# Reordering of start-up work across TensorE, ScalarE and VectorE, an early Sqrt warm-up, and a reordered VectorE tail for the last group

A Trainium2 kernel in raw Bass, reviewed for correctness before it was run.

## The reference

~~~python
import numpy as np
import jax
import jax.numpy as jnp
def _softmax(x, axis=-1):
    return jax.nn.softmax(x, axis=axis)
def _gelu(x):
    return jax.nn.gelu(x, approximate=True)
def _silu(x):
    return jax.nn.silu(x)
def _sigmoid(x):
    return jax.nn.sigmoid(x)
def _layernorm(x, axis=-1, eps=1e-05):
    m = jnp.mean(x, axis=axis, keepdims=True)
    v = jnp.var(x, axis=axis, keepdims=True)
    return (x - m) / jnp.sqrt(v + eps)
def _scatter_add(tgt, idx, src, axis=0):
    return tgt.at[idx].add(src)
def _segment_sum(src, seg, n):
    return jax.ops.segment_sum(src, seg, n)
kernel_name = 'mk_dlrm_tower_d1_rec_r8_28bdd8'
def setup_inputs(seed: int=0):
    np.random.seed(seed)
    _w = jnp.asarray
    def _rec_inputs():
        import jax
        import jax.numpy as jnp
        _tk = jax.random.key(seed)
        ids = jnp.stack([jax.random.randint(jax.random.fold_in(_tk, 200 + f), (512,), 0, v, jnp.int32) for f, v in enumerate([1250, 12500, 12500, 1250, 12500, 1250, 1250, 1000, 1250, 1250, 1000, 1250, 1250, 1000, 1000, 125000, 125000, 1000, 12500, 1250, 1250, 1000, 125000, 12500, 12500, 1000])], axis=1)
        tbl_0 = 0.05 * jax.random.normal(jax.random.fold_in(_tk, 500 + 0), (1250, 64), jnp.float32)
        tbl_1 = 0.05 * jax.random.normal(jax.random.fold_in(_tk, 500 + 1), (12500, 64), jnp.float32)
        tbl_2 = 0.05 * jax.random.normal(jax.random.fold_in(_tk, 500 + 2), (12500, 64), jnp.float32)
        tbl_3 = 0.05 * jax.random.normal(jax.random.fold_in(_tk, 500 + 3), (1250, 64), jnp.float32)
        tbl_4 = 0.05 * jax.random.normal(jax.random.fold_in(_tk, 500 + 4), (12500, 64), jnp.float32)
        tbl_5 = 0.05 * jax.random.normal(jax.random.fold_in(_tk, 500 + 5), (1250, 64), jnp.float32)
        tbl_6 = 0.05 * jax.random.normal(jax.random.fold_in(_tk, 500 + 6), (1250, 64), jnp.float32)
        tbl_7 = 0.05 * jax.random.normal(jax.random.fold_in(_tk, 500 + 7), (1000, 64), jnp.float32)
        tbl_8 = 0.05 * jax.random.normal(jax.random.fold_in(_tk, 500 + 8), (1250, 64), jnp.float32)
        tbl_9 = 0.05 * jax.random.normal(jax.random.fold_in(_tk, 500 + 9), (1250, 64), jnp.float32)
        tbl_10 = 0.05 * jax.random.normal(jax.random.fold_in(_tk, 500 + 10), (1000, 64), jnp.float32)
        tbl_11 = 0.05 * jax.random.normal(jax.random.fold_in(_tk, 500 + 11), (1250, 64), jnp.float32)
        tbl_12 = 0.05 * jax.random.normal(jax.random.fold_in(_tk, 500 + 12), (1250, 64), jnp.float32)
        tbl_13 = 0.05 * jax.random.normal(jax.random.fold_in(_tk, 500 + 13), (1000, 64), jnp.float32)
        tbl_14 = 0.05 * jax.random.normal(jax.random.fold_in(_tk, 500 + 14), (1000, 64), jnp.float32)
        tbl_15 = 0.05 * jax.random.normal(jax.random.fold_in(_tk, 500 + 15), (125000, 64), jnp.float32)
        tbl_16 = 0.05 * jax.random.normal(jax.random.fold_in(_tk, 500 + 16), (125000, 64), jnp.float32)
        tbl_17 = 0.05 * jax.random.normal(jax.random.fold_in(_tk, 500 + 17), (1000, 64), jnp.float32)
        tbl_18 = 0.05 * jax.random.normal(jax.random.fold_in(_tk, 500 + 18), (12500, 64), jnp.float32)
        tbl_19 = 0.05 * jax.random.normal(jax.random.fold_in(_tk, 500 + 19), (1250, 64), jnp.float32)
        tbl_20 = 0.05 * jax.random.normal(jax.random.fold_in(_tk, 500 + 20), (1250, 64), jnp.float32)
        tbl_21 = 0.05 * jax.random.normal(jax.random.fold_in(_tk, 500 + 21), (1000, 64), jnp.float32)
        tbl_22 = 0.05 * jax.random.normal(jax.random.fold_in(_tk, 500 + 22), (125000, 64), jnp.float32)
        tbl_23 = 0.05 * jax.random.normal(jax.random.fold_in(_tk, 500 + 23), (12500, 64), jnp.float32)
        tbl_24 = 0.05 * jax.random.normal(jax.random.fold_in(_tk, 500 + 24), (12500, 64), jnp.float32)
        tbl_25 = 0.05 * jax.random.normal(jax.random.fold_in(_tk, 500 + 25), (1000, 64), jnp.float32)
        _rk = jax.random.fold_in(_tk, 7)
        r_dense_t = 7.22013e-05 + 1.00017 * jax.random.normal(jax.random.fold_in(_rk, 101), (512, 256), jnp.float32)
        W_top1 = 0.0360844 * jax.random.normal(jax.random.fold_in(_tk, 801), (768, 512), jnp.float32)
        W_top2 = 0.0441942 * jax.random.normal(jax.random.fold_in(_tk, 802), (512, 256), jnp.float32)
        W_top3 = 0.0625 * jax.random.normal(jax.random.fold_in(_tk, 803), (256, 1), jnp.float32)
        b_top1 = jnp.zeros((512,), jnp.float32)
        b_top2 = jnp.zeros((256,), jnp.float32)
        return (r_dense_t, ids, tbl_0, tbl_1, tbl_2, tbl_3, tbl_4, tbl_5, tbl_6, tbl_7, tbl_8, tbl_9, tbl_10, tbl_11, tbl_12, tbl_13, tbl_14, tbl_15, tbl_16, tbl_17, tbl_18, tbl_19, tbl_20, tbl_21, tbl_22, tbl_23, tbl_24, tbl_25, W_top1, b_top1, W_top2, b_top2, W_top3)
    r_dense_t, ids, tbl_0, tbl_1, tbl_2, tbl_3, tbl_4, tbl_5, tbl_6, tbl_7, tbl_8, tbl_9, tbl_10, tbl_11, tbl_12, tbl_13, tbl_14, tbl_15, tbl_16, tbl_17, tbl_18, tbl_19, tbl_20, tbl_21, tbl_22, tbl_23, tbl_24, tbl_25, W_top1, b_top1, W_top2, b_top2, W_top3 = _rec_inputs()
    def _L0_rec_setup():
        import jax, jax.numpy as jnp
        import numpy as np
        EPS = 1e-05
        NI = 33
        TRIL_I, TRIL_J = np.tril_indices(NI, k=-1)
        def layer_norm(x, g, b):
            m = jnp.mean(x, axis=-1, keepdims=True)
            v = jnp.mean(jnp.square(x - m), axis=-1, keepdims=True)
            return (x - m) * jax.lax.rsqrt(v + EPS) * g + b
        key = jax.random.key(seed)
        ks = jax.random.split(key, 8)
        B, D_DENSE, N_SP, D_SP = (4096, 256, 26, 64)
        E, PROJ, MAXD, NFLAT = (128, 32, 512, 528)
        dense_t = jax.random.normal(ks[0], (B, D_DENSE), dtype=jnp.float32)
        sparse_t = jax.random.normal(ks[1], (B, N_SP, D_SP), dtype=jnp.float32)
        Wd = jax.random.normal(ks[2], (E, D_DENSE), dtype=jnp.float32) / np.sqrt(D_DENSE)
        Ws = jax.random.normal(ks[3], (E, D_SP), dtype=jnp.float32) / np.sqrt(D_SP)
        Wsi = jax.random.normal(ks[4], (PROJ, N_SP), dtype=jnp.float32) / np.sqrt(N_SP)
        Wl = jax.random.normal(ks[5], (MAXD, NFLAT), dtype=jnp.float32) / np.sqrt(NFLAT)
        gd = jnp.ones((E,), jnp.float32)
        bd = jnp.zeros((E,), jnp.float32)
        gs = jnp.ones((E,), jnp.float32)
        bs = jnp.zeros((E,), jnp.float32)
        gsi = jnp.ones((PROJ,), jnp.float32)
        bsi = jnp.zeros((PROJ,), jnp.float32)
        gl = jnp.ones((MAXD,), jnp.float32)
        bl = jnp.zeros((MAXD,), jnp.float32)
        return {'dense_t': dense_t, 'sparse_t': sparse_t, 'Wd': Wd, 'gd': gd, 'bd': bd, 'Ws': Ws, 'gs': gs, 'bs': bs, 'Wsi': Wsi, 'gsi': gsi, 'bsi': bsi, 'Wl': Wl, 'gl': gl, 'bl': bl, 'dims_in_use': 384}
    _L0_rec_all = _L0_rec_setup()
    _L0_rec_in = {k: v for k, v in _L0_rec_all.items() if k in ('Wd', 'gd', 'bd', 'Ws', 'gs', 'bs', 'Wsi', 'gsi', 'bsi', 'Wl', 'gl', 'bl')}
    del _L0_rec_all
    return {'r_dense_t': r_dense_t, 'ids': ids, 'tbl_0': tbl_0, 'tbl_1': tbl_1, 'tbl_2': tbl_2, 'tbl_3': tbl_3, 'tbl_4': tbl_4, 'tbl_5': tbl_5, 'tbl_6': tbl_6, 'tbl_7': tbl_7, 'tbl_8': tbl_8, 'tbl_9': tbl_9, 'tbl_10': tbl_10, 'tbl_11': tbl_11, 'tbl_12': tbl_12, 'tbl_13': tbl_13, 'tbl_14': tbl_14, 'tbl_15': tbl_15, 'tbl_16': tbl_16, 'tbl_17': tbl_17, 'tbl_18': tbl_18, 'tbl_19': tbl_19, 'tbl_20': tbl_20, 'tbl_21': tbl_21, 'tbl_22': tbl_22, 'tbl_23': tbl_23, 'tbl_24': tbl_24, 'tbl_25': tbl_25, 'W_top1': W_top1, 'b_top1': b_top1, 'W_top2': W_top2, 'b_top2': b_top2, 'W_top3': W_top3, 'L0_rec_Wd': _L0_rec_in['Wd'], 'L0_rec_gd': _L0_rec_in['gd'], 'L0_rec_bd': _L0_rec_in['bd'], 'L0_rec_Ws': _L0_rec_in['Ws'], 'L0_rec_gs': _L0_rec_in['gs'], 'L0_rec_bs': _L0_rec_in['bs'], 'L0_rec_Wsi': _L0_rec_in['Wsi'], 'L0_rec_gsi': _L0_rec_in['gsi'], 'L0_rec_bsi': _L0_rec_in['bsi'], 'L0_rec_Wl': _L0_rec_in['Wl'], 'L0_rec_gl': _L0_rec_in['gl'], 'L0_rec_bl': _L0_rec_in['bl']}
def reference(r_dense_t, ids, tbl_0, tbl_1, tbl_2, tbl_3, tbl_4, tbl_5, tbl_6, tbl_7, tbl_8, tbl_9, tbl_10, tbl_11, tbl_12, tbl_13, tbl_14, tbl_15, tbl_16, tbl_17, tbl_18, tbl_19, tbl_20, tbl_21, tbl_22, tbl_23, tbl_24, tbl_25, W_top1, b_top1, W_top2, b_top2, W_top3, L0_rec_Wd, L0_rec_gd, L0_rec_bd, L0_rec_Ws, L0_rec_gs, L0_rec_bs, L0_rec_Wsi, L0_rec_gsi, L0_rec_bsi, L0_rec_Wl, L0_rec_gl, L0_rec_bl):
    import jax
    import jax.numpy as jnp
    def _L0_rec_ref(dense_t, sparse_t, Wd, gd, bd, Ws, gs, bs, Wsi, gsi, bsi, Wl, gl, bl, dims_in_use):
        import jax, jax.numpy as jnp
        import numpy as np
        EPS = 1e-05
        NI = 33
        TRIL_I, TRIL_J = np.tril_indices(NI, k=-1)
        def layer_norm(x, g, b):
            m = jnp.mean(x, axis=-1, keepdims=True)
            v = jnp.mean(jnp.square(x - m), axis=-1, keepdims=True)
            return (x - m) * jax.lax.rsqrt(v + EPS) * g + b
        x = layer_norm(dense_t @ Wd.T, gd, bd)
        y = layer_norm(jnp.einsum('bnd,ed->bne', sparse_t, Ws), gs, bs)
        y = jnp.einsum('bne,pn->bep', y, Wsi)
        y = layer_norm(y, gsi, bsi)
        y = jnp.swapaxes(y, 1, 2)
        T = jnp.concatenate([x[:, None, :], y], axis=1)
        Z = jnp.einsum('bnd,bmd->bnm', T, T)
        Zflat = Z[:, TRIL_I, TRIL_J]
        out = layer_norm(Zflat @ Wl.T, gl, bl)
        maxd = out.shape[-1]
        mask = (jnp.arange(maxd) < dims_in_use).astype(out.dtype)
        return out * mask
    e = jnp.stack([tbl_0[ids[:, 0]], tbl_1[ids[:, 1]], tbl_2[ids[:, 2]], tbl_3[ids[:, 3]], tbl_4[ids[:, 4]], tbl_5[ids[:, 5]], tbl_6[ids[:, 6]], tbl_7[ids[:, 7]], tbl_8[ids[:, 8]], tbl_9[ids[:, 9]], tbl_10[ids[:, 10]], tbl_11[ids[:, 11]], tbl_12[ids[:, 12]], tbl_13[ids[:, 13]], tbl_14[ids[:, 14]], tbl_15[ids[:, 15]], tbl_16[ids[:, 16]], tbl_17[ids[:, 17]], tbl_18[ids[:, 18]], tbl_19[ids[:, 19]], tbl_20[ids[:, 20]], tbl_21[ids[:, 21]], tbl_22[ids[:, 22]], tbl_23[ids[:, 23]], tbl_24[ids[:, 24]], tbl_25[ids[:, 25]]], axis=1)
    z = _L0_rec_ref(r_dense_t, e, L0_rec_Wd, L0_rec_gd, L0_rec_bd, L0_rec_Ws, L0_rec_gs, L0_rec_bs, L0_rec_Wsi, L0_rec_gsi, L0_rec_bsi, L0_rec_Wl, L0_rec_gl, L0_rec_bl, 384)
    z = z.reshape(z.shape[0], -1)
    h = jnp.concatenate([z, r_dense_t], axis=1)
    h = jnp.maximum(h @ W_top1 + b_top1, 0.0)
    h = jnp.maximum(h @ W_top2 + b_top2, 0.0)
    y = h @ W_top3
    return y
_drawn_inputs = setup_inputs
def setup_inputs(seed=0):
    import zlib
    import numpy as np
    out = dict(_drawn_inputs(seed))
    spreads = {'b_top1': (0.0, 0.1),
     'b_top2': (0.0, 0.1),
     'L0_rec_gd': (1.0, 0.6),
     'L0_rec_bd': (0.0, 0.8),
     'L0_rec_gs': (1.0, 0.6),
     'L0_rec_bs': (0.0, 0.1),
     'L0_rec_gsi': (1.0, 0.2),
     'L0_rec_bsi': (0.0, 0.1),
     'L0_rec_gl': (1.0, 0.2),
     'L0_rec_bl': (0.0, 0.1)}
    factors = {}
    for name, (base, spread) in spreads.items():
        noise = np.random.default_rng([zlib.crc32(name.encode()), seed]).standard_normal(out[name].shape)
        drawn = base * np.exp(spread * noise) if base else spread * noise
        out[name] = jnp.asarray(drawn.astype(out[name].dtype))
    for name, factor in factors.items():
        out[name] = (out[name] * factor).astype(out[name].dtype)
    return out
~~~

## The kernel before

This version passed the check below.

Parts that the change does not touch are left out, as marked.

~~~python
from contextlib import ExitStack
import numpy as np
import concourse.bass as bass
from concourse import mybir
ALU = mybir.AluOpType
ACT = mybir.ActivationFunctionType
AX_X = mybir.AxisListType.X
F32 = mybir.dt.float32
BF16 = mybir.dt.bfloat16
I32 = mybir.dt.int32
P = 128
EPS = 1e-5
B = 512
NF = 26
D = 64
E = 128
PR = 32
DENSE = 256
OUT = 512
KEPT = 384
H1 = 512
H2 = 256
GROUP = 128
NG = B // GROUP
TILES = GROUP * NF // P
PAIRS = TILES // 2
HALF = TILES // 2
QS = 16
QUARTERS = GROUP // QS
BLOCKS = QUARTERS // 2
QUAD = 4 * D
ITEMS = 2 * PR + 3
SLOTS = QS // 4
NB = GROUP // 4
KC = PR // 8
ROW_ONE, ROW_S, ROW_XS = 32, 64, 96
ROWS_X = ROW_XS + 1
def span(k):
    return P * k // NF, (P * k + P - 1) // NF
SPANS = [span(k)[1] - span(k)[0] + 1 for k in range(HALF)]
AT = [sum(SPANS[:k]) for k in range(HALF)]
NSPAN = sum(SPANS)
# ... lines 43 to 50 left out
LAST_PAIR = [(QS * NF * (c + 1) - 1) // P for c in range(BLOCKS)]
FIRST_PAIR = [QS * NF * c // P for c in range(BLOCKS)]
STEPS = NG * PAIRS
QUADS = STEPS // 2
QUADS_AHEAD = 3
TICKS = 4
END = 130
# ... lines 58 to 69 left out
STACKING = 16 * 2 * 4
COPIED = 2 * 4
ACT_PARTS = [(1, 1), (1, 2), (1, 3), (3, 2), (3, 3)]
POOL_PARTS = [(2, 0), (2, 1), (2, 2), (2, 3)]
DVE_PARTS = [(a, r) for a in range(4) for r in range(4) if (a, r) not in ACT_PARTS + POOL_PARTS]
EARLY = NB // 2
NTU, NPC = 2, 2
# ... lines 77 to 79 left out
def dlrm_tower(nc, t):
    ctx = ExitStack()
    with ctx:
        def sb(name, shape, dt=F32):
            return ctx.enter_context(nc.sbuf_tensor(name, shape, dt))
        def pb(name, shape):
            return ctx.enter_context(nc.psum_tensor(name, shape, F32))
        def sem(name):
            return ctx.enter_context(nc.semaphore(name))
# ... lines 89 to 103 left out
        T = sb("T", [P, GROUP // 2, ITEMS])
# ... lines 105 to 166 left out
        ones = sb("ones", [P, P])
        eps = sb("eps", [P, 1])
        warm = sb("warm", [P, 1])
        TU = [pb(f"tu{i}", [P, 512]) for i in range(NTU)]
        PC = [pb(f"pc{i}", [P, QS, PR]) for i in range(NPC)]
        PY = [pb(f"py{i}", [P, QS, PR]) for i in range(2)]
        PZ = pb("pz", [P, 512])
        PZv = PZ[:, 0:SLOTS * ITEMS].rearrange("p (b c) -> p c b", c=ITEMS)
        PF = pb("pf", [P, 512])
# ... lines 176 to 182 left out
        gathered = [sem(f"gathered{pair}") for pair in range(STEPS)]
        consts_ready = sem("consts_ready")
        t_done = sem("t_done")
        wc_done = sem("wc_done")
# ... lines 187 to 291 left out
        def _(pool):
            pool.memset(eps[:, :], EPS).then_inc(consts_ready, 1)
            pool.memset(ones[:, :], 1.0).then_inc(consts_ready, 1)
            pool.memset(mbd[:, :], 0.0).then_inc(consts_ready, 1)
            pool.wait_ge(l_ids, 16)
            def gather(pairs):
# ... lines 298 to 310 left out
            gather(range(6))
            pool.memset(T[:, :, ITEMS - 1:ITEMS], 1.0).then_inc(consts_ready, 1)
            pool.memset(fold[:, :, :], 0.0).then_inc(consts_ready, 1)
            pool.memset(foldx[:, :], 0.0).then_inc(consts_ready, 1)
            for i in range(2):
                pool.memset(zx[i][:, :, :], 0.0).then_inc(consts_ready, 1)
            pool.wait_ge(consts_ready, 8)
            for i in range(2):
                pool.memset(zx[i][ROW_ONE:ROW_ONE + 1, :, :], 1.0).then_inc(consts_ready, 1)
            gather(range(6, STEPS))
            last = NG - 1
# ... lines 322 to 331 left out
        def _(pe):
# ... lines 333 to 418 left out
                mm.then_inc(m1_done, 1)
            def mlp1_dense(g, m):
                for c in (3, 4):
                    pe.matmul(layer1(g, m), w1[:, c, P * m:P * m + P], denseT[:, c - 3, GROUP * g:GROUP * (g + 1)],
                              start=(c == 3), stop=False)
            def mlp1_rest(g, c):
                pe.wait_ge(zT_odd if c % 2 else zT_even, c // 2 + 1)
                for m in range(H1 // P):
                    mm = pe.matmul(layer1(g, m), w1[:, c, P * m:P * m + P], zT[:, c, :], start=False, stop=(c == 2))
                    if c == 2:
                        mm.then_inc(m1_done, 1)
            def mlp2(g):
                if g < NG - 1:
                    pe.wait_ge(h1_ready, (g + 1) * (H1 // P))
                    for m in range(H2 // P):
                        for c in range(H1 // P):
                            mm = pe.matmul(layer2(g, m), w2[:, c, P * m:P * m + P], h1[:, c, :],
                                           start=(c == 0), stop=(c == H1 // P - 1))
                else:
                    pe.wait_ge(y_ready, g)
                    for c in range(H1 // P):
                        pe.wait_ge(h1_odd if c % 2 else h1_even, c // 2 + 1)
                        for m in range(H2 // P):
                            mm = pe.matmul(layer2(g, m), w2[:, c, P * m:P * m + P], h1[:, c, :],
                                           start=(c == 0), stop=(c == H1 // P - 1))
                mm.then_inc(m2_done, 1)
            def mlp3(g):
                if g < NG - 1:
                    pe.wait_ge(h2_ready, g + 1)
                else:
                    pe.wait_ge(h2_even, 1)
                    pe.wait_ge(h2_odd, 1)
                for c in range(H2 // P):
                    mm = pe.matmul(layer3(g), w3[:, c:c + 1], h2[:, c, :],
                                   start=(c == 0), stop=(c == H2 // P - 1))
                mm.then_inc(m3_done, 1)
            def bias_sums():
                pe.wait_ge(consts_ready, 2)
                pe.wait_ge(wsi_ready, 1)
                pe.matmul(PZ[:, 0:PR], ones[0:NF, :], wsi_rows[0:NF, 0, :], start=True, stop=True).then_inc(sc_done, 1)
            def spread_matrix():
                pe.wait_ge(l_proj, 16)
                pe.wait_ge(wsT_ready, 1)
                pe.transpose(TU[1][:, 0:P], wsT, ident).then_inc(wc_done, 1)
                pe.wait_ge(wc_ready, 1)
                pe.matmul(TU[1][:, P:2 * P], wc[:, :], wc[:, :], start=True, stop=True).then_inc(m_done, 1)
            def x_projected():
                pe.wait_ge(wd_ready, 1)
                pe.wait_ge(l_dense, 32)
                for g in range(NG):
                    for c in range(DENSE // P):
                        mm = pe.matmul(PF[:, E * g:E * g + E], denseT[:, c, GROUP * g:GROUP * (g + 1)], wdT[:, c, :],
                                       start=(c == 0), stop=(c == DENSE // P - 1))
                mm.then_inc(x_done, 1)
            def x_transposes():
                pe.wait_ge(x_rows_ready, 1)
                for g in range(NG):
                    mm = pe.transpose(PF[:, GROUP * g:GROUP * (g + 1)], x_rows[:, g, :], ident)
                mm.then_inc(xt_done, 1)
            def x_sums():
                pe.wait_ge(xT_ready, 1)
                pe.matmul(PF[0:1, :], ones[:, 0:1], xT[:, :], start=True, stop=True).then_inc(xs_done, 1)
            def folded_weights():
                pe.wait_ge(fold_ready, 1)
                pe.wait_ge(xs_ready, 1)
                for k in range(KC):
                    pe.matmul(PF[0:ROWS_X, :], fold[:, k, :], wl[:, k, :], start=(k == 0), stop=False)
                pe.matmul(PF[0:ROWS_X, :], foldx[:, :], wlx[:, :], start=False, stop=True).then_inc(w5_done, 1)
            spread_matrix()
            bias_sums()
            x_projected()
            x_transposes()
            transposes(0)
            spread_products(0)
            transposes(1)
            spread_products(1)
            for tick in range(END):
                for m in blocks_at(tick, 19):
                    gram_products(m, 1)
                for step in pairs_at(tick, 0):
                    combine(step)
                for g in groups_at(tick, 36, NG - 3):
                    flat_layer(g, 2)
                for g in groups_at(tick, 75, NG - 3):
                    mlp2(g)
                for g in groups_at(tick, 63, NG - 3):
                    mlp1(g, 1)
                if tick == 23:
                    folded_weights()
                for g in groups_at(tick, 69, NG - 3):
                    mlp1(g, 2)
                for g in groups_at(tick, 53, NG - 3):
                    z_transposes(g)
                for i in quads_at(tick, -16):
                    transposes(i)
                for g in groups_at(tick, 40, NG - 3):
                    flat_layer(g, 3)
                for g in groups_at(tick, 58, NG - 3):
                    mlp1(g, 0)
                for g in groups_at(tick, 32, NG - 3):
                    flat_layer(g, 1)
                for m in blocks_at(tick, 15):
                    gram_products(m, 0)
                for g in groups_at(tick, 69, NG - 3):
                    mlp1(g, 3)
                for g in groups_at(tick, 48, NG - 3):
                    flat_layer(g, 4)
                for g in groups_at(tick, 31, NG - 3):
                    flat_layer(g, 0)
                for m in blocks_at(tick, 3):
                    project(m)
                if tick == 11:
                    x_sums()
                for i in quads_at(tick, -12):
                    spread_products(i)
            last = NG - 1
            end = BLOCKS * NG - 1
            gram_products(end - 7, 0)
            mlp3(0)
            project(end - 6)
            spread_products(QUADS - 8)
            gram_products(end - 7, 1)
            transposes(QUADS - 7)
            combine(STEPS - 19)
            flat_layer(1, 0)
            combine(STEPS - 18)
            flat_layer(1, 1)
            flat_layer(1, 2)
            combine(STEPS - 17)
            flat_layer(1, 3)
            spread_products(QUADS - 7)
            transposes(QUADS - 6)
            gram_products(end - 6, 0)
            project(end - 5)
            flat_layer(1, 4)
            combine(STEPS - 16)
            combine(STEPS - 15)
            combine(STEPS - 14)
            transposes(QUADS - 5)
            gram_products(end - 6, 1)
            spread_products(QUADS - 6)
            project(end - 4)
            combine(STEPS - 13)
            z_transposes(1)
            gram_products(end - 5, 0)
            spread_products(QUADS - 5)
# ... lines 565 to 629 left out
        def _(act):
# ... lines 631 to 633 left out
            def spread_matrix():
                act.wait_ge(wc_done, 1)
                act.activation(wc[:, :], TU[1][:, 0:P], ACT.Copy, scale=float(E) ** -0.5).then_inc(wc_ready, 1)
                act.wait_ge(m_done, 1)
                act.wait_ge(consts_ready, 3)
                act.activation(mbd[0:D, 0:D], TU[1][0:D, P:P + D], ACT.Copy)
                act.activation(mbd[D:P, D:P], TU[1][D:P, P + D:2 * P], ACT.Copy).then_inc(mbd_ready, 1)
            def embT_copy(i):
                act.wait_ge(t_done, i + 1)
                act.activation(embT[:, i % 2, :], TU[i % NTU][:, 0:QUAD], ACT.Copy).then_inc(embT_ready, 1)
            def u_spread(i):
                act.wait_ge(u_ms_ready, i + 1)
                act.activation(u_sd[:, i % 2, :], u_ms[:, i % 2, :], ACT.Sqrt).then_inc(u_sd_ready, 1)
            def c_copy(m):
                act.wait_ge(c_done, m + 1)
# ... lines 649 to 655 left out
            def y_spread(m):
                act.wait_ge(y_ms_ready, 2 * m + 2)
                act.activation(y_sd[:, m % 2, :, :], y_ms[:, m % 2, :, :], ACT.Sqrt, bias=eps[:, :]).then_inc(y_sd_ready, 1)
            def gram_copy(m, half):
                g, q = m // BLOCKS, 2 * (m % BLOCKS) + half
# ... lines 661 to 668 left out
            def x_sums_copy(g):
                act.wait_ge(consts_ready, 10)
                act.wait_ge(xs_ready, 1)
                wait_if_any(act, f_done, g - 1)
                act.activation(zx[g % 2][ROW_XS:ROW_XS + 1, :, :].rearrange("p a b -> p (a b)"),
                               xs[ROW_XS:ROW_XS + 1, g, :, :].rearrange("p a b -> p (a b)"),
                               ACT.Copy).then_inc(zx_xs_ready, 1)
            def f_spread(g):
                act.wait_ge(f_mv_ready, g + 1)
                act.activation(f_sd[:, :], f_mv[:, 1:2], ACT.Sqrt, bias=eps[:, :]).then_inc(f_sd_ready, 1)
            def z_scaled(g):
                act.wait_ge(l_late, 16 * 12)
                act.wait_ge(tz_done, g + 1)
                for c in range(KEPT // P):
                    a = act.activation(zT[:, c, :], f_bank(g)[:, P * c:P * c + P], ACT.Identity, scale=glbl[:, 0, c:c + 1], bias=glbl[:, 1, c:c + 1])
                a.then_inc(zT_ready, 1)
            def h1_relu(g):
                if g < NG - 1:
                    act.wait_ge(m1_done, (g + 1) * (H1 // P))
                for m in range(H1 // P):
                    if g == NG - 1:
                        act.wait_ge(m1_done, g * (H1 // P) + m + 1)
                    act.activation(h1[:, m, :], layer1(g, m), ACT.Relu, bias=b1[:, m:m + 1]).then_inc(h1_ready, 1)
            def h2_relu(g):
                act.wait_ge(m2_done, g + 1)
                for m in range(H2 // P):
                    a = act.activation(h2[:, m, :], layer2(g, m), ACT.Relu, bias=b2[:, m:m + 1])
                a.then_inc(h2_ready, 1)
            def even_z_scaled(g):
                act.wait_ge(tz_done, g + 1)
                for c in (0, 2):
                    act.activation(zT[:, c, :], f_bank(g)[:, P * c:P * c + P], ACT.Identity, scale=glbl[:, 0, c:c + 1],
                                   bias=glbl[:, 1, c:c + 1]).then_inc(zT_even, 1)
            def even_h1_relu(g):
                for m in (0, 2):
                    act.wait_ge(m1_done, g * (H1 // P) + m + 1)
                    act.activation(h1[:, m, :], layer1(g, m), ACT.Relu, bias=b1[:, m:m + 1]).then_inc(h1_even, 1)
            def even_h2_relu(g):
                act.wait_ge(m2_done, g + 1)
                act.activation(h2[:, 0, :], layer2(g, 0), ACT.Relu, bias=b2[:, 0:1]).then_inc(h2_even, 1)
            def y_copy(g):
                act.wait_ge(m3_done, g + 1)
                act.activation(y_row[0:1, GROUP * g:GROUP * (g + 1)], layer3(g),
                               ACT.Copy).then_inc(y_ready, 1)
            def xs_copy():
                act.wait_ge(xs_done, 1)
                act.activation(xs[ROW_XS:ROW_XS + 1, :, :, :].rearrange("p g a b -> p (g a b)"), PF[0:1, :],
                               ACT.Copy).then_inc(xs_ready, 1)
            def wl5_copy():
                act.wait_ge(w5_done, 1)
                act.activation(wl5[0:ROWS_X, :], PF[0:ROWS_X, :], ACT.Copy).then_inc(wl5_ready, 1)
            def stack_copy(g, k):
                act.wait_ge(gram_ready, QUARTERS * (g + 1))
                wait_if_any(act, merged, g - 1)
                a, r = 2 + k // 4, k % 4
                act.activation(z[g % 2][PR * r:PR * r + PR, :, a, :, :], folded(g, a, r, slice(0, NB)),
                               ACT.Copy).then_inc(copied, 1)
            def late_stack(g, samples):
                act.wait_ge(gram_ready, QUARTERS * (g + 1))
                for a, r in ACT_PARTS:
                    i = act.activation(z[g % 2][PR * r:PR * r + PR, :, a, :, samples], folded(g, a, r, samples), ACT.Copy)
                i.then_inc(late_stacked, 1)
            def x_spread():
                act.wait_ge(x_done, 1)
                for g in range(NG):
                    a = act.activation(xsq[:, g, :], PF[:, E * g:E * g + E], ACT.Square, scale=float(E) ** -0.5,
                                       accum_out=x_ms[:, g:g + 1])
                a.then_inc(x_ms_ready, 1)
                act.wait_ge(x_ms_ready, 1)
                act.activation(x_sd[:, :], x_ms[:, :], ACT.Sqrt, bias=eps[:, :]).then_inc(x_sd_ready, 1)
            def x_scaled():
                act.wait_ge(xt_done, 1)
                act.activation(xT[:, :], PF[:, :], ACT.Identity, scale=gdbd[:, 0:1],
                               bias=gdbd[:, 1:2]).then_inc(xT_ready, 1)
            spread_matrix()
            x_spread()
            embT_copy(0)
            x_scaled()
            embT_copy(1)
            u_spread(0)
            embT_copy(2)
            u_spread(1)
            for tick in range(END):
                if tick == 9:
                    xs_copy()
                for m in blocks_at(tick, 5):
                    y_spread(m)
                for g in groups_at(tick, 66, NG - 3):
                    h1_relu(g)
                for i in quads_at(tick, -19):
                    embT_copy(i)
                for m in blocks_at(tick, 15):
                    gram_copy(m, 1)
                for k in range(8):
                    for g in groups_at(tick, 13 + k, NG - 1):
                        stack_copy(g, k)
                for g in groups_at(tick, 11, NG - 2):
                    x_sums_copy(g)
                for i in quads_at(tick, -10):
                    u_spread(i)
                for m in blocks_at(tick, 11):
                    gram_copy(m, 0)
                if tick == 70:
                    wl5_copy()
                for g in groups_at(tick, -43):
                    x_columns(g)
                for g in groups_at(tick, 71, NG - 3):
                    h2_relu(g)
                for g in groups_at(tick, 44, NG - 3):
                    f_spread(g)
                for m in blocks_at(tick, -5):
                    c_copy(m)
                for g in groups_at(tick, 52, NG - 3):
                    z_scaled(g)
                for g in groups_at(tick, 72, NG - 3):
                    y_copy(g)
                for m in blocks_at(tick, -1):
                    y_square(m)
            last = NG - 1
            end = BLOCKS * NG - 1
            embT_copy(QUADS - 7)
            y_spread(end - 6)
            u_spread(QUADS - 8)
            gram_copy(end - 7, 1)
            c_copy(end - 5)
            u_spread(QUADS - 7)
            gram_copy(end - 6, 0)
            embT_copy(QUADS - 6)
            y_square(end - 5)
            y_spread(end - 5)
            x_sums_copy(last - 1)
            f_spread(1)
            c_copy(end - 4)
            gram_copy(end - 6, 1)
            u_spread(QUADS - 6)
            y_square(end - 4)
            embT_copy(QUADS - 5)
            gram_copy(end - 5, 0)
            z_scaled(1)
            y_spread(end - 4)
            gram_copy(end - 5, 1)
            embT_copy(QUADS - 4)
            u_spread(QUADS - 5)
            gram_copy(end - 4, 0)
            embT_copy(QUADS - 3)
            c_copy(end - 3)
            u_spread(QUADS - 4)
            gram_copy(end - 4, 1)
            y_square(end - 3)
            stack_copy(last - 1, 0)
            stack_copy(last - 1, 1)
            y_spread(end - 3)
            x_columns(3)
            embT_copy(QUADS - 2)
            stack_copy(last - 1, 2)
            stack_copy(last - 1, 3)
            c_copy(end - 2)
            stack_copy(last - 1, 4)
            h1_relu(1)
            u_spread(QUADS - 3)
            gram_copy(end - 3, 0)
            u_spread(QUADS - 2)
            y_square(end - 2)
            stack_copy(last - 1, 5)
            y_spread(end - 2)
            embT_copy(QUADS - 1)
            stack_copy(last - 1, 6)
            h2_relu(1)
# ... lines 837 to 840 left out
            y_copy(1)
            u_spread(QUADS - 1)
            y_square(end - 1)
            y_spread(end - 1)
# ... lines 845 to 865 left out
        def _(dve):
# ... lines 867 to 871 left out
            def bias_parts():
# ... lines 873 to 884 left out
                dve.tensor_copy(bias_r[:, :, :], acc9[:, E:].unsqueeze(1).to_broadcast([P, QS, PR])).then_inc(bias_ready, 1)
            def place(k):
                if k == 0:
                    dve.wait_ge(wsi_ready, 1)
                n = SPANS[k]
                dve.tensor_tensor(wbd[:, AT[k]:AT[k] + n, :], wsi_rows[:, k, :].unsqueeze(1).to_broadcast([P, n, PR]),
                                  in_span[:, AT[k]:AT[k] + n].unsqueeze(2).to_broadcast([P, n, PR]),
                                  ALU.mult).then_inc(wbd_ready, 1)
            def x_normalised():
                dve.wait_ge(x_sd_ready, 1)
                dve.reciprocal(x_r[:, :], x_sd[:, :]).then_inc(x_r_ready, 1)
# ... lines 896 to 898 left out
            def fold_weights():
                dve.wait_ge(l_late, 16 * 12)
                dve.wait_ge(consts_ready, 10)
                ga, gB, ba, bB = (gb[:, i, :] for i in range(4))
                chain(dve.tensor_tensor(gg[:, 0, :], ga, gB, ALU.mult))
# ... lines 904 to 947 left out
            def scale_rows(i):
                dve.wait_ge(u_sd_ready, i + 1)
                dve.reciprocal(u_r[:, i % 2, :], u_sd[:, i % 2, :]).then_inc(u_r_ready, 1)
                dve.wait_ge(u_r_ready, i + 1)
                rows = emb[:, 4 * i:4 * i + 4, :]
                dve.tensor_tensor(rows, rows, u_r[:, i % 2, :].unsqueeze(2).to_broadcast([P, 4, D]),
                                  ALU.mult).then_inc(scaled, 1)
            def y_sums(m):
                for half in range(2):
                    dve.wait_ge(ysq_ready, 2 * m + half + 1)
                    dve.tensor_reduce(y_ms[:, m % 2, half, :], ysq[:, half, :, :], AX_X, ALU.add).then_inc(y_ms_ready, 1)
            def normalise(m):
                dve.wait_ge(y_sd_ready, m + 1)
                dve.reciprocal(y_r[:, m % 2, :, :], y_sd[:, m % 2, :, :]).then_inc(y_r_ready, 1)
                dve.wait_ge(y_r_ready, m + 1)
                at = QS * (m % BLOCKS)
                for half in range(2):
                    to = T[:, at + QS // 2 * half:at + QS // 2 * (half + 1), 0:2 * PR].rearrange("p b (s c) -> p b s c", s=2)
                    dve.tensor_tensor(to, PY[half][:, :, :].rearrange("p (b s) c -> p b s c", s=2),
                                      y_r[:, m % 2, half, :].rearrange("p (b s) -> p b s", s=2).unsqueeze(3)
                                      .to_broadcast([P, QS // 2, 2, PR]), ALU.mult).then_inc(T_ready, 1)
            def merge(g):
                if g < NG - 1:
                    dve.wait_ge(stacked[g % 2], STACKING * (g // 2 + 1))
                    dve.wait_ge(copied, COPIED * (g + 1))
                else:
                    dve.wait_ge(late_stacked, 3)
                dve.stream_shuffle(zm[g % 2][:, ::-1, :, :].rearrange("p k a b -> p a k b"), z[g % 2][:, 1, :, :, :],
                                   [PR - 1 - i for i in range(PR)]).then_inc(turned, 1)
                dve.wait_ge(turned, g + 1)
                dve.copy_predicated(zm[g % 2][:, :, :, :], mask[:, :].unsqueeze(2).unsqueeze(3).to_broadcast([P, KC, 4, NB]),
                                    z[g % 2][:, 0, :, :, :].rearrange("p a k b -> p k a b")).then_inc(merged, 1)
            def late_stack(g, samples):
                dve.wait_ge(gram_ready, QUARTERS * (g + 1))
                for a, r in DVE_PARTS:
                    i = dve.tensor_copy(z[g % 2][PR * r:PR * r + PR, :, a, :, samples], folded(g, a, r, samples))
                i.then_inc(late_stacked, 1)
            def z_stats(g):
                dve.wait_ge(f_done, g + 1)
                dve.bn_stats(f_bn[:, :], f_bank(g)[:, :]).then_inc(f_bn_ready, 1)
                dve.wait_ge(f_bn_ready, g + 1)
                dve.bn_aggr(f_mv[:, :], f_bn[:, :]).then_inc(f_mv_ready, 1)
            def z_normalised(g):
                dve.wait_ge(f_sd_ready, g + 1)
                dve.reciprocal(f_r[:, :], f_sd[:, :]).then_inc(f_r_ready, 1)
                dve.wait_ge(f_r_ready, g + 1)
                dve.tensor_scalar(znorm[:, :], f_bank(g)[:, 0:KEPT], f_mv[:, 0:1], f_r[:, :],
                                  ALU.subtract, ALU.mult).then_inc(znorm_ready, 1)
            def odd_z_scaled(g):
                dve.wait_ge(tz_done, g + 1)
                dve.tensor_scalar(zT[:, 1, :], PZ[:, P:2 * P], glbl[:, 0, 1:2], glbl[:, 1, 1:2], ALU.mult, ALU.add).then_inc(zT_odd, 1)
            def odd_h1_relu(g):
                for m in (1, 3):
                    dve.wait_ge(m1_done, g * (H1 // P) + m + 1)
                    dve.tensor_scalar(h1[:, m, :], layer1(g, m), b1[:, m:m + 1], 0.0, ALU.add, ALU.max).then_inc(h1_odd, 1)
            def odd_h2_relu(g):
                dve.wait_ge(m2_done, g + 1)
                dve.tensor_scalar(h2[:, 1, :], layer2(g, 1), b2[:, 1:2], 0.0, ALU.add, ALU.max).then_inc(h2_odd, 1)
            def linear_features(g, a):
                if a == 0:
                    dve.wait_ge(gram_ready, (g + 1) * QUARTERS)
                    wait_if_any(dve, f_done, g - 1)
                of = gram[PR * a:PR * a + PR, g % 2, :, :]
                dve.tensor_copy(zx[g % 2][0:PR, a, :], of[:, 2 * PR + a % 2, :])
                i = dve.tensor_copy(zx[g % 2][ROW_S:ROW_S + PR, a, :], of[:, ITEMS - 1, :])
                if a == 3:
                    i.then_inc(linear_ready, 1)
            centre_ws()
            centre_wsi()
            centre_wd()
            bias_parts()
            x_normalised()
            gamma_weights()
            for k in range(12):
                place(k)
            u_sums(0)
            place(12)
            scale_rows(0)
            for tick in range(END):
                if tick == 15:
                    fold_weights()
                for m in blocks_at(tick, 11):
                    normalise(m)
                for m in blocks_at(tick, 8):
                    y_sums(m)
                for g in groups_at(tick, 52, NG - 3):
                    z_normalised(g)
                for g in groups_at(tick, 32, NG - 3):
                    linear_features(g, 3)
                for k in pairs_at(tick, 45, KC):
                    scale_wl(k)
                for i in quads_at(tick, -3):
                    scale_rows(i)
                for g in groups_at(tick, 17, NG - 2):
                    linear_features(g, 1)
                for g in groups_at(tick, 23, NG - 2):
                    linear_features(g, 2)
                for g in groups_at(tick, 50, NG - 3):
                    z_stats(g)
                for i in quads_at(tick, -7):
                    u_sums(i)
                for g in groups_at(tick, 31, NG - 3):
                    merge(g)
                for g in groups_at(tick, 14, NG - 2):
                    linear_features(g, 0)
            last = NG - 1
            end = BLOCKS * NG - 1
            scale_rows(QUADS - 9)
            linear_features(1, 3)
            merge(1)
            u_sums(QUADS - 8)
            y_sums(end - 6)
            normalise(end - 6)
            scale_rows(QUADS - 8)
            u_sums(QUADS - 7)
            scale_rows(QUADS - 7)
            y_sums(end - 5)
            z_stats(1)
            normalise(end - 5)
            u_sums(QUADS - 6)
            z_normalised(1)
            y_sums(end - 4)
            scale_rows(QUADS - 6)
            normalise(end - 4)
            u_sums(QUADS - 5)
            scale_rows(QUADS - 5)
            u_sums(QUADS - 4)
            scale_rows(QUADS - 4)
            u_sums(QUADS - 3)
            y_sums(end - 3)
            normalise(end - 3)
            linear_features(last - 1, 0)
            u_sums(QUADS - 2)
            scale_rows(QUADS - 3)
            linear_features(last - 1, 1)
            linear_features(last - 1, 2)
            y_sums(end - 2)
            linear_features(last - 1, 3)
            scale_rows(QUADS - 2)
            normalise(end - 2)
            merge(last - 1)
            u_sums(QUADS - 1)
            scale_rows(QUADS - 1)
            y_sums(end - 1)
            normalise(end - 1)
            z_stats(last - 1)
            z_normalised(last - 1)
            y_sums(end)
            normalise(end)
            late_stack(last, slice(EARLY, NB))
            merge(last)
            for k in range(4):
                linear_features(last, k)
            z_stats(last)
            z_normalised(last)
            odd_z_scaled(last)
            odd_h1_relu(last)
            odd_h2_relu(last)
def layouts(inputs):
    f32 = np.float32
    a = {k: np.asarray(v) for k, v in inputs.items()}
    tables = [a[f"tbl_{f}"] for f in range(NF)]
    base = np.cumsum([0] + [x.shape[0] for x in tables[:-1]]).astype(np.int32)
    row = np.arange(HALF * P)
    out = {"tables": np.concatenate(tables, axis=0)}
    half, c, b, s = np.meshgrid(np.arange(2), np.arange(BLOCKS), np.arange(SLOTS), np.arange(4), indexing="ij")
    order = (NB * s + SLOTS * (2 * c + half) + b).reshape(-1)
    ids = a["ids"].reshape(NG, GROUP, NF)[:, order].reshape(NG * TILES, P).T
    out["index_parts"] = np.concatenate([ids, base[row % NF].reshape(HALF, P).T], axis=1)
    wsT = np.concatenate([a["L0_rec_Ws"].T] * 2, axis=0)
    out["proj_w"] = np.concatenate([np.eye(P, dtype=f32), wsT], axis=1)
    in_span = np.zeros((P, NSPAN), f32)
    for k in range(HALF):
        for p in range(P):
            in_span[p, AT[k] + (P * k + p) // NF - span(k)[0]] = 1
    wsi_rows = a["L0_rec_Wsi"].T[(row % NF).reshape(HALF, P).T]
    out["comb_w"] = np.concatenate([wsi_rows.reshape(P, HALF * PR), in_span, np.tile(a["L0_rec_gs"], (P, 1)),
                                    a["L0_rec_gd"][:, None], a["L0_rec_bd"][:, None]], axis=1)
    out["bs"] = a["L0_rec_bs"]
    sel9 = np.zeros((2, D, 3, E + PR), f32)
    for i in range(9):
        sel9[:, i, i // 3, :E] = sel9[:, i, i % 3, E:] = 1
    out["sel9"] = sel9.reshape(P, 3, E + PR)
    out["wdT"] = np.ascontiguousarray(a["L0_rec_Wd"].T.reshape(DENSE // P, P, E).transpose(1, 0, 2))
    out["denseT"] = np.ascontiguousarray(a["r_dense_t"].T.reshape(DENSE // P, P, B).transpose(1, 0, 2))
    wl_in, gsi, bsi = a["L0_rec_Wl"], a["L0_rec_gsi"], a["L0_rec_bsi"]
    wl = np.zeros((P, KC, OUT), f32)
    gb = np.zeros((P, 4, KC), f32)
    sel = np.zeros((P, 2, KC, PR), f32)
    mask = np.zeros((P, KC), np.int32)
    for p in range(P):
        for k in range(KC):
            if gram_entry(p, k):
                i, c = gram_entry(p, k)
                wl[p, k, :] = wl_in[:, (i + 1) * i // 2 + c + 1]
                gb[p, :, k] = gsi[c], gsi[i], bsi[c], bsi[i]
                sel[p, 0, k, c] = sel[p, 1, k, i] = 1
                mask[p, k] = p % PR > KC * (p // PR) + k
    out |= {"wl": wl, "gb": gb, "sel": sel, "mask": mask}
    out["wlx"] = np.stack([wl_in[:, (i + 1) * i // 2] for i in range(PR)], axis=0)
    out["gbsi"] = np.stack([gsi, bsi], axis=1)
    glbl = np.stack([a["L0_rec_gl"][:KEPT], a["L0_rec_bl"][:KEPT]])
    out["glbl"] = np.ascontiguousarray(glbl.reshape(2, KEPT // P, P).transpose(2, 0, 1))
    w1 = np.concatenate([a["W_top1"][:KEPT], a["W_top1"][OUT:]], axis=0)
    out["w1"] = np.ascontiguousarray(w1.reshape(-1, P, H1).transpose(1, 0, 2))
    out["b1"] = np.ascontiguousarray(a["b_top1"].reshape(-1, P).T)
    out["w2"] = np.ascontiguousarray(a["W_top2"].reshape(-1, P, H2).transpose(1, 0, 2))
    out["b2"] = np.ascontiguousarray(a["b_top2"].reshape(-1, P).T)
    out["w3"] = np.ascontiguousarray(a["W_top3"].reshape(-1, P).T)
    return out
def kernel(**inputs):
    import concourse.bacc as bacc
    from concourse.bass_utils import run_bass_kernel_spmd
    nc = bacc.Bacc("TRN2", target_bir_lowering=False, num_devices=1)
    arrays = {f"{k}_dram": v for k, v in layouts(inputs).items()}
    t = {k[:-5]: nc.dram_tensor(k, v.shape, mybir.dt.from_np(v.dtype), kind="ExternalInput").ap()
         for k, v in arrays.items()}
    t["out"] = nc.dram_tensor("y_dram", (B, 1), F32, kind="ExternalOutput").ap()
    dlrm_tower(nc, t)
    r = run_bass_kernel_spmd(nc, [arrays], core_ids=[0])
    return r.results[0]["y_dram"]
~~~

## The change

The change shortens the kernel's start and end by issuing work in a different order on each engine. At the start, the first quad's transposes, spread products and row sums go ahead of the dense-feature transposes, most of the `place` calls move behind `scale_rows(0)`, and a dummy Sqrt on `warm` brings in the activation table early. At the end, VectorE's calls for the last group are rearranged around its odd-chunk share of the top MLP. The arithmetic and the semaphores themselves stay the same.

~~~diff
--- before.py
+++ after.py
@@ -486,11 +486,11 @@
                 pe.matmul(PF[0:ROWS_X, :], foldx[:, :], wlx[:, :], start=False, stop=True).then_inc(w5_done, 1)
             spread_matrix()
             bias_sums()
             x_projected()
-            x_transposes()
             transposes(0)
             spread_products(0)
+            x_transposes()
             transposes(1)
             spread_products(1)
             for tick in range(END):
                 for m in blocks_at(tick, 19):
@@ -739,16 +739,18 @@
             def x_scaled():
                 act.wait_ge(xt_done, 1)
                 act.activation(xT[:, :], PF[:, :], ACT.Identity, scale=gdbd[:, 0:1],
                                bias=gdbd[:, 1:2]).then_inc(xT_ready, 1)
+            act.wait_ge(consts_ready, 2)
+            act.activation(warm[:, :], eps[:, :], ACT.Sqrt)
             spread_matrix()
+            embT_copy(0)
             x_spread()
-            embT_copy(0)
+            u_spread(0)
             x_scaled()
             embT_copy(1)
-            u_spread(0)
+            u_spread(1)
             embT_copy(2)
-            u_spread(1)
             for tick in range(END):
                 if tick == 9:
                     xs_copy()
                 for m in blocks_at(tick, 5):
@@ -1015,15 +1017,16 @@
             centre_ws()
             centre_wsi()
             centre_wd()
             bias_parts()
-            x_normalised()
             gamma_weights()
-            for k in range(12):
+            for k in range(3):
                 place(k)
             u_sums(0)
-            place(12)
+            x_normalised()
             scale_rows(0)
+            for k in range(3, 13):
+                place(k)
             for tick in range(END):
                 if tick == 15:
                     fold_weights()
                 for m in blocks_at(tick, 11):
@@ -1098,12 +1101,12 @@
             merge(last)
             for k in range(4):
                 linear_features(last, k)
             z_stats(last)
-            z_normalised(last)
             odd_z_scaled(last)
             odd_h1_relu(last)
             odd_h2_relu(last)
+            z_normalised(last)
 def layouts(inputs):
     f32 = np.float32
     a = {k: np.asarray(v) for k, v in inputs.items()}
     tables = [a[f"tbl_{f}"] for f in range(NF)]
~~~

## The check

The check is the build for the chip, then a run in the instruction-level simulator with its race detector on. The run must end, and the outputs must be finite and agree with the reference within bounds. The ways it can end:

A. it passes
B. a data race: two accesses to the same memory (SBUF, PSUM or DRAM) that nothing orders, a PSUM bank conflict among them
C. a semaphore race: a wait that different increments can meet, or an increment or clear that is not ordered with a wait and can change what the wait sees
D. deadlock or hang: instructions wait on each other for ever, whether the build finds the cycle, the simulator stops, or the run times out
E. NaN or inf turns up in an output or on the way
F. wrong values: finite, but they differ from the reference by more than the check allows
G. a read of memory that was never written or still holds another tile's data, or an access out of bounds
H. the build refuses the kernel: no space, an operand or instruction that the hardware rules do not allow, or a check of the builder such as low-precision accumulation
I. the chip stops the program with an error

## The review, before the run

**Tail on VectorE (least trust).** After the change, the VectorE program for `last = 3` ends `z_stats`, `odd_z_scaled`, `odd_h1_relu`, `odd_h2_relu`, `z_normalised`.

- `odd_z_scaled(3)` opens with `dve.wait_ge(tz_done, g + 1)`, that is `tz_done >= 4`.
- `tz_done` counts the groups that `z_transposes` has finished on TensorE, because `z_scaled(g)` uses the same threshold `g + 1`. The fourth increment must come from `z_transposes(3)`.
- The body of `z_transposes` is not shown. Its input is `znorm`, and the only visible producer signal for `znorm` is `.then_inc(znorm_ready, 1)` in `z_normalised`.
- `z_normalised` runs four times: group 0 in the tick loop, `z_normalised(1)`, `z_normalised(last - 1)` and `z_normalised(last)`. Before the stuck wait, `znorm_ready` is 3, while the transposes of group 3 need 4.

The fourth increment now lies behind the wait in VectorE's own program. The Trainium skill, in "PSUM — Partial Sum Buffer", says VectorE's queue is strict FIFO, so `z_normalised(3)` cannot overtake the blocked instruction.

The cycle is: VectorE waits for `tz_done` 4, TensorE waits for `znorm_ready` 4, and VectorE holds that increment further down. ScalarE joins it in `even_z_scaled(3)`, which also needs `tz_done` 4. The last `y_copy` and the output then never happen.

It would escape only if `z_transposes(3)` had no wait on `znorm_ready`. That would be a race on `znorm`, and the version before passed with the race detector on.

**Start-up, checked for a cycle.**
- TensorE: `x_projected`, `transposes(0)`, `spread_products(0)`, `x_transposes`.
- ScalarE: `embT_copy(0)` needs `t_done` 1. `x_spread` needs `x_done`, which precedes `transposes(0)`. `u_spread(0)` needs `u_ms_ready` 1, and `x_scaled` needs `xt_done`.
- VectorE: `u_sums(0)` follows `spread_products(0)`, which comes before `x_transposes`. `x_normalised` needs `x_sd_ready`, which ScalarE issues before `u_spread(0)`. `scale_rows(0)` needs `u_sd_ready` 1. Everything has an earlier supplier.
- `u_spread(1)` now precedes `embT_copy(2)`. It needs `u_sums(1)`, which VectorE runs at tick 1 (8·1 − 7) after `spread_products(1)`. That needs only `embT_copy(1)`, already issued.

**PSUM.**
- `PF`: `x_projected` writes, `x_spread` reads, and VectorE reads after `x_sd_ready`. `x_transposes` rewrites it after `x_rows_ready`, and `x_scaled` waits for `xt_done`. The order is the same as before.
- `TU[1]`: ScalarE's two `mbd` copies come before `embT_copy(0)` in its program, and `transposes(1)` still comes after `spread_products(0)`. `TU[0]` has no earlier user in the visible code.

**`wbd`.** `place(3..12)` now follow `scale_rows(0)`. The calls stay in order 0 to 12 and still give 13 increments of `wbd_ready`. `combine` is not shown. `wbd_ready` exists to order it behind the `place` calls.

**`emb`.** `scale_rows(0)` overwrites rows in place after `u_sd_ready`, which follows the sums and products of quad 0. This is unchanged.

**`warm`.** `act.wait_ge(consts_ready, 2)` covers the first two GpSimd memsets, `eps` and `ones`, and every visible increment of `consts_ready` comes from that engine. Nothing visible reads the result. Sqrt of 1e-5 is finite.

**Numerics, shapes, build.** No operand, dtype or formula changes. The new activation is an ordinary [128, 1] one.

Chances: A 2%, B 2%, C 1%, D 93%, E 0.3%, F 0.7%, G 0.5%, H 0.4%, I 0.1%.

Forecast: D

## The result

The version deadlocked.

~~~text
DeadlockException: Deadlock detected!
simulate(): machine quiescent with 55 timeline(s) still parked — deadlock:
  core 0 I-1437: parked on DeviceAcquire { device: Engine { engine: PE, component: WAIT_STAGE }, role: OTHER, parts: DeviceParts { mask: 65535, mode: 0 } }
  core 0 I-1437: parked on SemWait { wait: SyncWait { sync_type: semaphore, id: 226, ant_name: Some("znorm_ready"), wait_mode: sem_ge_imm, wait_value: Some(4), wait_reg: None }, receive_overhead_ns: 29 }
  core 0 I-1438: parked on DeviceAcquire { device: Engine { engine: PE, component: WAIT_STAGE }, role: OTHER, parts: DeviceParts { mask: 65535, mode: 0 } }
  core 0 I-1439: parked on DeviceAcquire { device: Engine { engine: PE, component: WAIT_STAGE }, role: OTHER, parts: DeviceParts { mask: 65535, mode: 0 } }
  core 0 I-1440: parked on DeviceAcquire { device: Engine { engine: PE, component: WAIT_STAGE }, role: OTHER, parts: DeviceParts { mask: 65535, mode: 0 } }
  core 0 I-1441: parked on DeviceAcquire { device: Engine { engine: PE, component: WAIT_STAGE }, role: OTHER, parts: DeviceParts { mask: 65535, mode: 0 } }
  core 0 I-1443: parked on DeviceAcquire { device: Engine { engine: PE, component: WAIT_STAGE }, role: OTHER, parts: DeviceParts { mask: 65535, mode: 0 } }
  core 0 I-1444: parked on DeviceAcquire { device: Engine { engine: PE, component: WAIT_STAGE }, role: OTHER, parts: DeviceParts { mask: 65535, mode: 0 } }
  core 0 I-1446: parked on DeviceAcquire { device: Engine { engine: PE, component: WAIT_STAGE }, role: OTHER, parts: DeviceParts { mask: 65535, mode: 0 } }
  core 0 I-1449: parked on DeviceAcquire { device: Engine { engine: PE, component: ISSUE_QUEUE }, role: OTHER, parts: DeviceParts { mask: 65535, mode: 0 } }
  core 0 I-1449: parked on DeviceAcquire { device: Engine { engine: PE, component: SEQ }, role: OTHER, parts: DeviceParts { mask: 65535, mode: 0 } }
  core 0 I-1948: parked on SemWait { wait: SyncWait { sync_type: semaphore, id: 168, ant_name: Some("tz_done"), wait_mode: sem_ge_imm, wait_value: Some(4), wait_reg: None }, receive_overhead_ns: 8 }
  core 0 I-1949: parked on DeviceAcquire { device: Engine { engine: Activation, component: WAIT_STAGE }, role: OTHER, parts: DeviceParts { mask: 65535, mode: 0 } }
  core 0 I-1951: parked on DeviceAcquire { device: Engine { engine: Activation, component: WAIT_STAGE }, role: OTHER, parts: DeviceParts { mask: 65535, mode: 0 } }
  core 0 I-1953: parked on DeviceAcquire { device: Engine { engine: Activation, component: WAIT_STAGE }, role: OTHER, parts: DevicePar
~~~

## The repair

A later version passed the same check. Against the failing version:

~~~diff
--- before.py
+++ after.py
@@ -482,20 +482,20 @@
                 pe.wait_ge(fold_ready, 1)
                 pe.wait_ge(xs_ready, 1)
                 for k in range(KC):
                     pe.matmul(PF[0:ROWS_X, :], fold[:, k, :], wl[:, k, :], start=(k == 0), stop=False)
                 pe.matmul(PF[0:ROWS_X, :], foldx[:, :], wlx[:, :], start=False, stop=True).then_inc(w5_done, 1)
             spread_matrix()
             bias_sums()
             x_projected()
             transposes(0)
+            x_transposes()
             spread_products(0)
-            x_transposes()
             transposes(1)
             spread_products(1)
             for tick in range(END):
                 for m in blocks_at(tick, 19):
                     gram_products(m, 1)
                 for step in pairs_at(tick, 0):
                     combine(step)
                 for g in groups_at(tick, 36, NG - 3):
                     flat_layer(g, 2)
@@ -734,28 +734,28 @@
                     a = act.activation(xsq[:, g, :], PF[:, E * g:E * g + E], ACT.Square, scale=float(E) ** -0.5,
                                        accum_out=x_ms[:, g:g + 1])
                 a.then_inc(x_ms_ready, 1)
                 act.wait_ge(x_ms_ready, 1)
                 act.activation(x_sd[:, :], x_ms[:, :], ACT.Sqrt, bias=eps[:, :]).then_inc(x_sd_ready, 1)
             def x_scaled():
                 act.wait_ge(xt_done, 1)
                 act.activation(xT[:, :], PF[:, :], ACT.Identity, scale=gdbd[:, 0:1],
                                bias=gdbd[:, 1:2]).then_inc(xT_ready, 1)
+            spread_matrix()
             act.wait_ge(consts_ready, 2)
             act.activation(warm[:, :], eps[:, :], ACT.Sqrt)
-            spread_matrix()
+            x_spread()
             embT_copy(0)
-            x_spread()
+            x_scaled()
             u_spread(0)
-            x_scaled()
             embT_copy(1)
+            embT_copy(2)
             u_spread(1)
-            embT_copy(2)
             for tick in range(END):
                 if tick == 9:
                     xs_copy()
                 for m in blocks_at(tick, 5):
                     y_spread(m)
                 for g in groups_at(tick, 66, NG - 3):
                     h1_relu(g)
                 for i in quads_at(tick, -19):
                     embT_copy(i)
@@ -1013,25 +1013,26 @@
                 dve.tensor_copy(zx[g % 2][0:PR, a, :], of[:, 2 * PR + a % 2, :])
                 i = dve.tensor_copy(zx[g % 2][ROW_S:ROW_S + PR, a, :], of[:, ITEMS - 1, :])
                 if a == 3:
                     i.then_inc(linear_ready, 1)
             centre_ws()
             centre_wsi()
             centre_wd()
             bias_parts()
             gamma_weights()
-            for k in range(3):
+            for k in range(5):
+                place(k)
+            x_normalised()
+            for k in range(5, 12):
                 place(k)
             u_sums(0)
-            x_normalised()
+            place(12)
             scale_rows(0)
-            for k in range(3, 13):
-                place(k)
             for tick in range(END):
                 if tick == 15:
                     fold_weights()
                 for m in blocks_at(tick, 11):
                     normalise(m)
                 for m in blocks_at(tick, 8):
                     y_sums(m)
                 for g in groups_at(tick, 52, NG - 3):
                     z_normalised(g)
@@ -1096,22 +1097,22 @@
             z_stats(last - 1)
             z_normalised(last - 1)
             y_sums(end)
             normalise(end)
             late_stack(last, slice(EARLY, NB))
             merge(last)
             for k in range(4):
                 linear_features(last, k)
             z_stats(last)
+            z_normalised(last)
             odd_z_scaled(last)
             odd_h1_relu(last)
             odd_h2_relu(last)
-            z_normalised(last)
 def layouts(inputs):
     f32 = np.float32
     a = {k: np.asarray(v) for k, v in inputs.items()}
     tables = [a[f"tbl_{f}"] for f in range(NF)]
     base = np.cumsum([0] + [x.shape[0] for x in tables[:-1]]).astype(np.int32)
     row = np.arange(HALF * P)
     out = {"tables": np.concatenate(tables, axis=0)}
     half, c, b, s = np.meshgrid(np.arange(2), np.arange(BLOCKS), np.arange(SLOTS), np.arange(4), indexing="ij")
     order = (NB * s + SLOTS * (2 * c + half) + b).reshape(-1)
~~~

## Which parts matter

Each of these was run through the same check:

- the repair without its part at lines 491 to 492 (from `spread_products(0)`) of the failing version: passed the check
- the repair without its part at lines 743 to 752 (from `act.wait_ge(consts_ready, 2)`) of the failing version: passed the check
- only the part of the repair at lines 1105 to 1105 (from `odd_z_scaled(last)`) of the failing version: failed with a data race ("RaceCondition: Single-core race (core 0) / READ(f_r) without proper synchronization with prior op WRITE(f_r) which is DVE instruction #327, but this READ is only synchronized with DVE instructions through #325. / Prior Instruction I-2561 : DVE Reciprocal wait:S[f_sd_ready]>=4 out=[dt.float32@f_r_set:[[1, 128], [1, 1]]] in=[dt.float32@f_sd_set:[[1, 128], [1, 1]]]  update:S[f_r_ready]++1")
- the repair without its part at lines 1108 to 1108 (from `z_normalised(last)`) of the failing version: failed with a data race ("RaceCondition: Single-core race (core 0) / READ(f_r) without proper synchronization with prior op WRITE(f_r) which is DVE instruction #327, but this READ is only synchronized with DVE instructions through #325. / Prior Instruction I-2561 : DVE Reciprocal wait:S[f_sd_ready]>=4 out=[dt.float32@f_r_set:[[1, 128], [1, 1]]] in=[dt.float32@f_sd_set:[[1, 128], [1, 1]]]  update:S[f_r_ready]++1")
- only the part of the repair at lines 491 to 492 (from `spread_products(0)`) of the failing version: deadlocked, as before
- only the part of the repair at lines 743 to 752 (from `act.wait_ge(consts_ready, 2)`) of the failing version: deadlocked, as before

## Why

**The fault.** The last hunk of the change moves one call at the end of VectorE's program. Before the change the order was `z_stats(last)`, `z_normalised(last)`, `odd_z_scaled(last)`, `odd_h1_relu(last)`, `odd_h2_relu(last)`. After it, `z_normalised(last)` stands last.

**VectorE's code order.** With `last` = 3, the waiter comes first: `odd_z_scaled(3)` opens with `dve.wait_ge(tz_done, g + 1)`, that is `tz_done` >= 4. The holder comes after it: `z_normalised(3)` ends in `.then_inc(znorm_ready, 1)`. The earlier calls are group 0 in the tick loop, then `z_normalised(1)` and `z_normalised(last - 1)`, so `znorm_ready` stands at 3.

**TensorE.** I-1437 is parked on `znorm_ready` with `wait_value: Some(4)`. The body of `z_transposes` is left out, but group 3 is the only group whose normalised rows could bring the value to 4. The fourth `tz_done` must come from the transposes behind this wait. TensorE therefore waits for an increment that stands in VectorE's program after VectorE's own wait, and VectorE waits for TensorE.

**ScalarE.** I-1948 is parked on `tz_done` with value 4, and its neighbours are parked at the Activation wait stage. This matches `even_z_scaled(3)`. It is a victim, not a member of the cycle, since neither of the other two waits needs it first. The printed list is cut off before any VectorE line, so VectorE's place in the cycle is read from the code.

**What cures it.** The repair puts `z_normalised(last)` back before `odd_z_scaled(last)` (line 1105) and removes the call after `odd_h2_relu(last)` (line 1108). VectorE then raises `znorm_ready` to 4 before it waits for `tz_done` 4. This is a cure: no wait is weakened, and the increment that VectorE's wait depends on now stands ahead of that wait in VectorE's program.

**Both lines are needed.** Inserting line 1105 without deleting line 1108 leaves two calls of `z_normalised(3)`, and both runs in that state failed with a race on `f_r`. In the first call, `f_r_ready` goes from 3 to 4, so the wait for 4 orders the read after that call's reciprocal. In the second call the semaphore is already at 4, so the wait passes at once and orders nothing against the second `reciprocal`. That fits the message: the read is synchronised only through #325, while the write is #327. The report of a race in place of the deadlock agrees with the insertion breaking the cycle.

**What is unrelated.** The repair passed without its TensorE start-up part (lines 491 to 492) and also without its ScalarE start-up part (lines 743 to 752). Either part alone still deadlocked. The failing run also got through start-up, since TensorE had reached a wait for the fourth group.

**Not settled.** The VectorE start-up part (`place`, `x_normalised`, `u_sums(0)`) was not tested separately. Moving `z_normalised(last)` alone, with every start-up order left as in the failing version, is the smallest repair that the counting supports. It was not run.

## On a chip

It would hang a chip too: the cycle is built of semaphore waits whose missing increments stand behind those same waits, and the Trainium skill, in "Debugging Trainium Hangs", lists an unsatisfiable set of semaphore waits as a cause of kernel hangs, ending in an execution timeout. This rests on that page and on the order of the code; no chip run is shown.

## The review in hindsight

The review was right in letter and in cause. What decided it was comparing a count with a position: "Before the stuck wait, `znorm_ready` is 3, while the transposes of group 3 need 4", together with seeing that the fourth increment lay behind VectorE's own wait for `tz_done`. It inferred the wait hidden in `z_transposes` from the version before having passed the race detector, and the tool then printed that wait, `znorm_ready` with value 4. It also said that ScalarE "joins" the cycle in `even_z_scaled(3)`. I-1948 fits a ScalarE wait there, but that wait is a victim of the cycle and not a link in it.

Its closing of the start-up reorder held as far as it was run: the repair passed with the failing version's TensorE order kept, and in another run with its ScalarE order kept. The failing version's VectorE start-up order was in no passing run, though the failing run got through it.

One step was stated more firmly than the code allows. "VectorE runs at tick 1 (8·1 − 7)" depends on `quads_at`, whose definition is left out, so the tick was an assumption about that helper. What the argument needed was that neither `u_sums(1)` nor any call ahead of it on VectorE requires something ScalarE issues after `u_spread(1)`. The forecast did not rest on it.

## What to carry to other kernels

When a call is moved within one engine's program, list the semaphores it increments and check that no wait now ahead of it depends on them, following the chain through the other engines and back. Count each semaphore at every wait that the call now follows, the last group included. When moving a call back, also delete the old copy: a second call that waits on the same count passes at once and orders nothing, as the race on `f_r` showed.
